# A change to a kernel

A Trainium2 kernel in raw Bass. Each change is traced through the code before it is run; then its result is given, and at the end why.

## The kernel

This version passes the check below. Parts that the changes do not touch are left out, as marked.

~~~python
from contextlib import ExitStack
import concourse.bass as bass
from concourse import mybir
ALU = mybir.AluOpType
ACT = mybir.ActivationFunctionType
AX_X = mybir.AxisListType.X
F32 = mybir.dt.float32
BF16 = mybir.dt.bfloat16
I32 = mybir.dt.int32
P = 128
SEG = 10
SLOT = SEG + 1
# ... lines 13 to 23 left out
def at_least(eng, sem, n):
    if isinstance(n, int) and n <= 0:
        return
    eng.wait_ge(sem, n)
def mamba_moe(nc, x, norm_w, W_in, conv_w, conv_b, W_dt, b_dt, W_B, W_C, A_log, D_param, W_out,
# ... lines 29 to 31 left out
    E, _, F = w1.shape
# ... lines 33 to 36 left out
    NWIN = (NSEG + SPW - 1) // SPW
    TILES = B * GRID // P
    TOK = B * T
    NT = TOK // P
    CAP = (TOK + E - 1) // E
    FC = F // P
    CT = CAP // P
# ... lines 44 to 52 left out
    with ExitStack() as ctx:
        def sb(name, shape, dt=F32):
            return ctx.enter_context(nc.sbuf_tensor(name, shape, dt))
        def sem(name):
            return ctx.enter_context(nc.semaphore(name))
# ... lines 58 to 95 left out
        iota_i = sb("iota_i", [P, P], I32)
# ... lines 97 to 114 left out
        bst2 = sb("bst2", [P, TILES, 6])
        mv2 = sb("mv2", [P, TILES, 2])
# ... lines 117 to 131 left out
        ps = ctx.enter_context(nc.psum_tensor("ps", [P, 8, 512], F32))
        CBANK = (3, 4)
        YB, PA, PB = 5, 6, 7
# ... lines 135 to 182 left out
        op_done = sem("op_done"); x1_done = sem("x1_done"); st2_done = sem("st2_done")
        rstd2_done = sem("rstd2_done"); h2_ready = sem("h2_ready"); h2T_done = sem("h2T_done")
        h2T_ready = sem("h2T_ready"); lg_done = sem("lg_done"); lg_ready = sem("lg_ready")
        stat_step = sem("stat_step"); stat2_step = sem("stat2_step")
# ... lines 187 to 194 left out
        def residual(o):
            return (xx, xnb) if o == NWIN - 1 else (xxr, h2b)
        def place_of(S):
            return S // SPW, S % SPW
        dAf = scr[:]
        hf_ = h[:].rearrange("p r c -> p (r c)")
        NS = E * CT
        def take(area, start, *shape):
            n = 1
            for d in shape:
                n *= d
            flat = area[:, start:start + n]
            names = "abcd"[:len(shape)]
            pat = " ".join(names)
# ... lines 209 to 227 stand in the diff
        AHEAD = 6
        xTs, o = take(z, o, 2, CAP)
        hTs, _ = take(hf_, 0, 2, FC, CAP)
        o = 0
        lga, o = take(dAf, o, NT * E)
# ... lines 233 to 260 stand in the diff
        totp = bst2[:].rearrange("p i c -> p (i c)")[:, 0:E]
        sidx = sb("sidx", [P, NS], I32)
        gidx = sb("gidx", [P, NS], I32)
        PRE, SLOTS, GATES = 0, 6, 7
# ... lines 265 to 271 stand in the diff
        tot_ready = sem("tot_ready"); pre_mm = sem("pre_mm"); pre_read = sem("pre_read")
        hi_ready = sem("hi_ready"); lo_ready = sem("lo_ready"); places_in = sem("places_in")
        gtw_done = sem("gtw_done"); slots_done = sem("slots_done"); gates_done = sem("gates_done")
        gs_ready = sem("gs_ready"); idx_ready = sem("idx_ready")
        xeT_done = sem("xeT_done"); xeT_ready = sem("xeT_ready"); up_done = sem("up_done")
        relu_a = sem("relu_a"); relu_b = sem("relu_b"); down_done = sem("down_done")
        fin_made = sem("fin_made"); xxe_ready = sem("xxe_ready")
        def sp_tail(sp):
            sp.dma_start(lga, lg_d.rearrange("(p k) e -> p (k e)", p=P)).then_inc(ld_lg, 16)
# ... lines 281 to 298 left out
        def pool_tail(pool):
            def gather(e):
                at_least(pool, xin_ready, e - WR + 1)
# ... lines 302 to 305 left out
                                            bass.IndirectOffsetOnAxis(ap=gidx[:, i:i + 1], axis=0),
                                            bounds_check=TOK - 1, oob_is_err=False).then_inc(gathered[e % WR], 16)
            def scatter(e):
                for t in range(CT):
                    i = CT * e + t
                    pool.indirect_dma_start(outr, bass.IndirectOffsetOnAxis(ap=sidx[:, i:i + 1], axis=0),
# ... lines 312 to 318 stand in the diff
                gather(e)
            pool.wait_ge(idx_ready, 2)
            for e in range(E):
                pool.wait_ge(fin_made, e + 1)
                scatter(e)
# ... lines 324 to 339 stand in the diff
                act.copy(xTs[:, q, :], ps[:, q, 0:CAP]).then_inc(xeT_ready, 1)
            def relu(e, q):
                act.wait_ge(up_done, 2 * e + 1)
                at_least(act, down_done, e - 1)
                act.activation(hTs[:, q, 0:2].rearrange("p c s -> p (c s)"), ps[:, 2 + 2 * q, :],
                               ACT.Relu).then_inc(relu_a, 1)
            def keep_xx(e, k):
                at_least(act, fin_made, e - WR + 1)
                act.copy(xxe[:, k], xs[:, k, :, DM:2 * DM]).then_inc(xxe_ready, 1)
            def take_in(e, k, loads):
                act.wait_ge(gathered[k], 16 * CT * loads)
                at_least(act, xeT_done, e - 1)
                act.copy(xin[:, k % 2], xs[:, k, :, 0:DM]).then_inc(xin_ready, 1)
# ... lines 353 to 365 left out
            with act.Fori(0, E // WR - 1) as g:
                for k in range(2, WR + 2):
                    turn_in(WR * g + k + 1, (k + 1) % 2)
                    relu(WR * g + k, k % 2)
                    take_in(WR * g + k + 2, (k + 2) % WR, g + 1 + (k + 2) // WR)
                    keep_xx(WR * g + k + 2, (k + 2) % WR)
# ... lines 372 to 417 stand in the diff
            dve.wait_ge(ex_done, 1)
            step(dve.tensor_reduce(se, v3(ex), AX_X, ALU.add))
            step(dve.reciprocal(gw, se))
            for f in range(3):
# ... lines 422 to 428 stand in the diff
                                     op0=ALU.add, op1=ALU.add).then_inc(idx_ready, 1)
            def relu(e, q):
                dve.wait_ge(up_done, 2 * e + 2)
                at_least(dve, down_done, e - 1)
                dve.tensor_scalar(hTs[:, q, 2:4].rearrange("p c s -> p (c s)"), ps[:, 3 + 2 * q, :], 0.0, None,
                                  ALU.max).then_inc(relu_b, 1)
            def take_out(e, k, before):
# ... lines 436 to 438 left out
                for t in range(CT):
                    ins = dve.scalar_tensor_tensor(out=fin[:, k, t, :], in0=ps[:, 6 + k % 2, t * P:(t + 1) * P],
                                                   scalar=gs[:, bass.ds(CT * e + t, 1)], in1=xxe[:, k, t, :],
                                                   op0=ALU.mult, op1=ALU.add)
# ... lines 443 to 445 left out
            dve.tensor_reduce(gs, ps[:, GATES, 0:3 * NS].rearrange("p (f c) -> p c f", c=NS), AX_X,
                              ALU.add).then_inc(gs_ready, 1)
# ... lines 448 to 463 left out
                if e + 2 < E:
                    relu(e + 2, e % 2)
        def pe_tail(pe):
            pe.wait_ge(tot_ready, 1)
            pe.matmul(ps[:, PRE, 0:E], tri[:], tot, start=True, stop=True).then_inc(pre_mm, 1)
# ... lines 469 to 485 stand in the diff
                pe.wait_ge(xin_ready, e + 1)
                at_least(pe, xeT_ready, e - 1)
                for t in range(CT):
                    ins = pe.transpose(ps[:, k, t * P:(t + 1) * P], xin[:, k, t, :], ident[:])
                ins.then_inc(xeT_done, 1)
# ... lines 491 to 541 left out
        def _(sp):
# ... lines 543 to 547 left out
            sp.dma_start(rs[:], residual_scale.unsqueeze(0).to_broadcast([P, 1])).then_inc(ld_small, 16)
# ... lines 549 to 583 left out
            def spread_b(S):
# ... lines 585 to 587 left out
                sp.dma_start(bb[:, S % RING, :], b_d[w, s].rearrange("(o n) c -> o (n c)", o=1)
                             .to_broadcast([P, NST * BS])).then_inc(ld_bb[S % RING], 16)
# ... lines 590 to 595 left out
            def spread_cp(S):
# ... lines 597 to 599 left out
                sp.dma_start(cc4[:, S % RING, :], c_d[w, s].rearrange("(o n) c -> o (n c)", o=1)
                             .to_broadcast([P, NP * BS])).then_inc(ld_cc[S % RING], 16)
# ... lines 602 to 612 left out
            def store_out(o, n):
                sp.wait_ge(h2_ready, o + 1)
                res, nrm2 = residual(o)
# ... lines 616 to 634 left out
            sp.dma_start(b0b[:].rearrange("p n b -> p (n b)"),
                         b0_d.rearrange("(o n) b -> o (n b)", o=1).to_broadcast([P, NST * B])).then_inc(ld_b0, 16)
# ... lines 637 to 670 left out
        def _(pool):
# ... lines 672 to 676 left out
            def ln_pool(v, part):
# ... lines 678 to 682 left out
                def step(ins):
                    n[0] += 1
                    ins.then_inc(ln_small, 1)
                    pool.wait_ge(ln_small, LNK * (v - 1) + n[0])
                if part == 0:
                    step(pool.tensor_tensor(lnp[:, 6:8, :], mv[:, :, 1].unsqueeze(1).to_broadcast([P, 2, TILES]),
                                            eps2[:], ALU.add))
                    step(pool.tensor_tensor(lnp[:, 0, :], lnp[:, 6, :], neghalf_e[:], ALU.pow))
                elif part == 1:
                    step(pool.tensor_tensor(lnp[:, 1, :], lnp[:, 7, :], neghalf_e[:], ALU.pow))
                    step(pool.tensor_tensor(nmean, mv[:, :, 0], minus4[:], ALU.mult))
                else:
                    step(pool.tensor_tensor(lnp[:, 2:4, :], nmean.unsqueeze(1).to_broadcast([P, 2, TILES]),
                                            lnp[:, 0:2, :], ALU.mult))
                    step(pool.tensor_tensor(a1, lnp[:, 0, :], ones4[:], ALU.add))
            def ln_pool_first():
                pool.wait_ge(ln_stat, 1)
                pool.tensor_tensor(lnp[:, 7, :], mv[:, :, 1], eps2[:, 1, :], ALU.add).then_inc(ln_first, 1)
                pool.tensor_tensor(nmean, mv[:, :, 0], minus4[:], ALU.mult).then_inc(ln_first, 1)
# ... lines 702 to 704 left out
                pool.tensor_tensor(lnp[:, 3, :], nmean, lnp[:, 1, :], ALU.mult).then_inc(ln_first, 1)
                pool.tensor_tensor(lnp[:, 6, :], mv[:, :, 1], eps2[:, 0, :], ALU.add).then_inc(ln_first, 1)
# ... lines 707 to 709 left out
                pool.tensor_tensor(lnp[:, 2, :], nmean, lnp[:, 0, :], ALU.mult).then_inc(ln_first, 1)
                pool.tensor_tensor(a1, lnp[:, 0, :], ones4[:], ALU.add).then_inc(ln_first, 1)
            def make_u(v, hf):
# ... lines 713 to 715 left out
                pool.tensor_tensor(u[:, v % 2, hf, :], dtb[:, v % 2, hf, :], xc[:, v % 3, hf, :],
                                   ALU.mult).then_inc(u_done, 1)
            def products(S, halves=range(H)):
# ... lines 719 to 725 left out
                for hf in halves:
                    us = cols(u[:, w % 2], hf)[:, :, SEG * s + 1:SEG * s + 1 + SEG]
                    for n0 in (0, nn):
                        o = hr[:, hf * RH + n0 * B:hf * RH + (n0 + nn) * B, 1:SLOT]
                        pool.tensor_tensor(
                            o.rearrange("p (n b) t -> p n b t", b=B),
                            us.unsqueeze(1).to_broadcast([P, nn, B, SEG]),
                            bb[:, S % RING, n0 * BS:(n0 + nn) * BS].rearrange("p (n b t) -> p n b t", b=B, t=SEG),
                            ALU.mult).then_inc(bm_done, 1)
            def c_last(S):
# ... lines 736 to 741 left out
                pool.tensor_tensor(m, m, cc4[:, S % RING, :].rearrange("p (r t) -> p r t", t=SEG)[:, :, 0:n]
                                   .unsqueeze(1).to_broadcast([P, H, NP * B, n]),
                                   ALU.mult).then_inc(cp_last if S == LS else cp_done, 1)
            def split_c(v):
                pool.wait_ge(cs_ready, v + 1)
                at_least(pool, st_cd, 16 * PARTS * v)
                for part in range(1, PARTS):
                    src = cs[:, part - 1]
                    pool.tensor_tensor(cs[:, part], src, upper_half(src), ALU.subtract).then_inc(cs_split, 1)
                    pool.wait_ge(cs_split, 2 * v + part)
            def root(k):
                pool.wait_ge(s8_ready, k + 1)
                pool.tensor_tensor(nrm8[:], s8[:], guard8[:], ALU.add).then_inc(nrt_done, 1)
                pool.wait_ge(nrt_done, k + 1)
                pool.tensor_tensor(fac8[:], nrm8[:], neghalf_e[0:B, 0:1], ALU.pow).then_inc(rec_done, 1)
            def out_pool(o):
# ... lines 758 to 763 stand in the diff
                pool.tensor_tensor(nbias2[:], nmean2[:], rstd2[:], ALU.mult).then_inc(rstd2_done, 1)
            pool.wait_ge(const_dve, 1)
            ln_pool_first()
            pool.memset(tri[:], 1.0).then_inc(const_pool, 1)
            pool.wait_ge(const_pool, 3)
            pool.affine_select(out=tri[:], in_=tri[:], compare_op=ALU.is_gt, fill=0.0, base=0,
                               pattern=[[1, P]], channel_multiplier=-1).then_inc(const_pool, 1)
            pool.iota(iota_i[:], [[1, P]], base=0, channel_multiplier=0).then_inc(const_pool, 1)
# ... lines 772 to 777 left out
            root(0)
            products(0, [0])
            make_u(0, 1)
            products(0, [1])
            for S in range(NSEG):
                w, s = place_of(S)
# ... lines 784 to 791 stand in the diff
                    if s == 0 and w > 0:
                        ln_pool(v2, 0)
                    if s == 1:
                        if w == 0:
                            ln_pool(v2, 0)
                    if s == 2:
# ... lines 798 to 801 left out
                if s == 4 and v1 < NWIN:
                    make_u(v1, 0)
                if S + 1 < NSEG:
                    products(S + 1, [0])
                    if s == 3 and 0 <= o < NWIN - 2:
                        out_pool(o)
# ... lines 808 to 813 stand in the diff
        def _(act):
            act.dma_start(win_n, W_in.rearrange("(k p) c -> p k c", p=P)).then_inc(ld_tap, 16)
            act.dma_start(conv_c[:], conv_w.rearrange("(k p) o t -> p k (o t)", p=P)).then_inc(ld_tap, 16)
            act.dma_start(nw[:], norm_w.rearrange("(p o) -> p o", o=1)).then_inc(ld_small, 16)
            act.dma_start(cbh[:], conv_b.rearrange("(k p) -> p k", p=P), allow_slow_non_contiguous=True).then_inc(ld_small, 16)
            act.wait_ge(ld_tap, 32)
            for k in range(TAPS):
                ins = act.activation(nat[:, k, :], win_n[:, 0, :], ACT.Identity, scale=conv_c[:, 0, k:k + 1])
            ins.then_inc(taps_a, 1)
            act.wait_ge(ld_small, 16 * N_SMALL)
            act.activation(asc[:], asc[:], ACT.Tanh, scale=0.1).then_inc(asc_s, 1)
            act.wait_ge(asc_s, 1)
            act.activation(asc[:], asc[:], ACT.Exp, scale=10.0).then_inc(asc_s, 1)
            act.wait_ge(asc_s, 2)
            act.mul(asc[:], asc[:], -1.0 / 16.0).then_inc(asc_s, 1)
            act.activation(rs[:], rs[:], ACT.Tanh, scale=0.5).then_inc(rs_s, 1)
# ... lines 830 to 832 left out
            def evac_xT(v):
                act.wait_ge(xT_done, v + 1)
                at_least(act, g_done, 2 * v)
                act.copy(xnT[:].rearrange("p b t -> p (b t)"), bank(PA)).then_inc(xnT_ready, 1)
            def decay(G):
# ... lines 838 to 841 left out
                elif S == 0:
                    act.wait_ge(tanh_done, 1)
                elif g == 0:
# ... lines 845 to 848 left out
                act.activation(region(G)[:, 0:(r1 - r0) * SLOT].rearrange("p (r c) -> p r c", c=SLOT)[:, :, 1:1 + n],
                               zall[:, r0:r1, SEG * s:SEG * s + n], ACT.Exp, scale=16.0).then_inc(exp_done, 1)
            def square_last(S, part):
# ... lines 852 to 855 left out
                act.activation(sqb[:].rearrange("p (b r) -> p r b", b=B)[:, r0 // B:r1 // B, :],
                               rows(h, S % RING)[:, r0:r1, SEG].rearrange("p (r b) -> p r b", b=B),
                               ACT.Square).then_inc(sq_done, 1)
            def norm_x(v):
                act.wait_ge(ln_small, LNK * v)
                at_least(act, xT_done, v)
                for i in range(TILES):
                    ins = act.activation(xnb[:, i, :], xt[:, i, :], ACT.Identity, scale=lnp[:, 1, i:i + 1],
                                         bias=lnp[:, 3, i:i + 1])
                ins.then_inc(xn_ready, 1)
            def add_norm(v):
                at_least(act, st_xx, 16 * v)
                for i in range(TILES):
                    ins = act.activation(xx[:, i, :], xt[:, i, :], ACT.Identity, scale=lnp[:, 4, i:i + 1],
                                         bias=lnp[:, 2, i:i + 1])
                ins.then_inc(xx_made, 1)
            def silu_x(v, hf):
# ... lines 873 to 876 left out
                src = bankc((PA, PB)[hf])
                act.activation(thx[:, hf, :], src, ACT.Tanh, bias=cbh[:, hf:hf + 1])
                act.activation(xc[:, v % 3, hf, :], src, ACT.Identity, bias=cbh[:, hf:hf + 1]).then_inc(x_read, 1)
# ... lines 880 to 884 left out
            def half_tanh_dt(v, hf):
                at_least(act, u_done, H * (v - 1))
                act.wait_ge(dt_done, 2 * v + hf + 1)
                act.activation(dtb[:, v % 2, hf, :], bankc((PA, PB)[hf]), ACT.Tanh, scale=0.5,
                               bias=bdt[:, hf:hf + 1]).then_inc(dt_read, 1)
            def evac_bc(v):
# ... lines 891 to 895 left out
                act.copy(cs[:, 0].rearrange("p (s b t) -> p b s t", s=SPW, b=B),
# ... lines 897 to 899 left out
                act.copy(bsb[32:32 + NST].rearrange("p s b t -> p b s t"),
                         grp(ps[32:32 + NST, PB, 0:B * COLS])[:, :, 1:COLS]
                         .rearrange("p b (s t) -> p b s t", t=SEG)).then_inc(bsb_ready, 1)
            def log_dt(v):
                act.wait_ge(dt_read, 2 * (v + 1))
                act.activation(dtb[:, v % 2], dtb[:, v % 2], ACT.Ln, scale=-0.5, bias=sgb[:, 0:1]).then_inc(ln_step, 1)
            def clamp_dt(v):
                act.wait_ge(ln_step, v + 1)
                act.activation(dtb[:, v % 2], dtb[:, v % 2], ACT.Tanh, scale=-0.5 / 0.0495,
                               bias=spb[:, 0:1]).then_inc(dt_step, 1)
            def scale_dt(v):
                act.wait_ge(dt_step, 2 * v + 1)
                act.activation(dtb[:, v % 2], dtb[:, v % 2], ACT.Copy, scale=0.0495 / 0.5, bias=0.0505).then_inc(dt_step, 1)
                act.wait_ge(dt_step, 2 * (v + 1))
            def make_h2(o):
                act.wait_ge(rstd2_done, 4 * (o + 1))
                res, nrm2 = residual(o)
# ... lines 917 to 921 left out
                for i in range(TILES):
                    ins = act.activation(nrm2[:, i, :], res[:, i, :], ACT.Identity, scale=rstd2[:, i:i + 1],
                                         bias=nbias2[:, i:i + 1])
                ins.then_inc(h2_ready, 1)
            def evac_h2T(o):
                act.wait_ge(h2T_done, o + 1)
                at_least(act, lg_done, o)
                act.copy(h2T[:].rearrange("p i m -> p (i m)"), bank(PB)).then_inc(h2T_ready, 1)
            def steps_tanh(v, half, k0, k1):
                if v >= NWIN:
                    return
                at_least(act, exp_done, NG * (SPW * (v - 1) + HALF * (half + 1)))
                t0 = half * HALF * SEG
                t1 = t0 + HALF * SEG
                for k in range(k0, k1):
                    hf, n = k // NST, k % NST
                    ins = act.activation(zrow[:, k, :, t0:t1],
                                         dtb[:, v % 2, hf, :].rearrange("p (b c) -> p b c", b=B)[:, :, 1 + t0:1 + t1],
                                         ACT.Tanh, scale=asc[:, hf, n:n + 1])
                if k1 == H * NST:
                    ins.then_inc(tanh_done, 1)
                elif v == 0 and half == 0:
# ... lines 944 to 946 left out
            act.activation(wT[:, 4:8, :].rearrange("p k c -> p (k c)"), bank(1), ACT.Identity,
                           scale=nwh[:, 0:1]).then_inc(w_x1, 1)
            act.wait_ge(wtr_done, 3)
            act.activation(wT[:, 8:10, :].rearrange("p k c -> p (k c)"), ps[:, 2, 0:2 * P], ACT.Identity, scale=nwh[:, 0:1])
            act.copy(wT[:, 10:12, :].rearrange("p k c -> p (k c)"), ps[:, 2, 2 * P:4 * P])
            evac_xT(0)
            act.wait_ge(wtr_done, 4)
            act.copy(wT[:, 12:16, :].rearrange("p k c -> p (k c)"), bank(3)).then_inc(w_rest, 1)
            act.wait_ge(wtr_done, 5)
            act.copy(wT[:, 16:18, :].rearrange("p k c -> p (k c)"), ps[:, 4, 0:2 * P]).then_inc(w_out, 1)
# ... lines 957 to 970 left out
            for S in range(NSEG):
                w, s = place_of(S)
                v1, v2, o = w + 1, w + 2, w - 1
                prep, ln, out_ = v1 < NWIN, v2 < NWIN, o >= 0
# ... lines 975 to 983 left out
                elif s == 1:
# ... lines 985 to 987 left out
                elif s == 2:
# ... lines 989 to 993 left out
                elif s == 3:
# ... lines 995 to 1000 left out
                elif s == 4:
                    if out_:
                        make_h2(o)
                elif s == 5:
# ... lines 1005 to 1009 left out
                elif s == 0:
                    steps_tanh(w, 1, 9, 10)
                elif s == 1:
                    steps_tanh(w, 1, 22, 23)
                elif s == 2:
                    steps_tanh(w, 1, 29, 30)
                elif s == 3:
                    steps_tanh(v1, 0, 1, 3)
                elif s == 4:
                    steps_tanh(v1, 0, 14, 15)
                elif s == 5:
# ... lines 1021 to 1031 left out
                if s == (3 if w == NWIN - 1 else 4) and out_:
# ... lines 1033 to 1038 left out
                elif s == 0:
                    steps_tanh(w, 1, 10, 22)
                elif s == 1:
# ... lines 1042 to 1047 left out
                elif s == 2:
# ... lines 1049 to 1056 left out
                elif s == 3:
                    steps_tanh(v1, 0, 3, 14)
                elif s == 4:
# ... lines 1060 to 1062 left out
                elif s == 5:
# ... lines 1064 to 1068 left out
        def _(dve):
# ... lines 1070 to 1079 left out
            dve.memset(guard8[:], (1e-8 / MAX_NORM) ** 2)
            dve.memset(spb[:], -0.0505 * 0.5 / 0.0495)
            dve.memset(sgb[:], 0.5 + 2.0 ** -24)
            dve.memset(ones_w[:], 1.0)
            dve.memset(ones_b[:], 1.0)
            dve.wait_ge(const_dve, 4)
# ... lines 1086 to 1098 stand in the diff
            def ln_in(v):
                src, ready, count = ((xt, ld_x0, 64), (xxr, ld_x1, 32), (xt, ld_x, 32 * (v - 1)))[min(v, 2)]
                ln_stats(v, src, bst, mv, ready, count, stat_step, ln_stat)
            def norm_x(v):
                src = (xt, xxr)[v]
                if v == 0:
# ... lines 1105 to 1108 left out
                for i in range(TILES):
                    ins = dve.tensor_scalar(xnb[:, i, :], src[:, i, :], lnp[:, 1, i:i + 1], lnp[:, 3, i:i + 1],
                                            ALU.mult, ALU.add)
                ins.then_inc(xn_ready, 1)
            def add_norm(v):
                src = (xt, xxr)[v]
# ... lines 1115 to 1117 left out
                for i in range(TILES):
                    ins = dve.tensor_scalar(xx[:, i, :], src[:, i, :], lnp[:, 4, i:i + 1], lnp[:, 2, i:i + 1],
                                            ALU.mult, ALU.add)
# ... lines 1121 to 1132 left out
            def scale_dt():
                dve.wait_ge(dt_step, 1)
                dve.tensor_scalar(dtb[:, 0], dtb[:, 0], 0.0495 / 0.5, 0.0505, ALU.mult, ALU.add).then_inc(dt_step, 1)
            def make_xc(v, hf):
                dve.wait_ge(x_read, 2 * v + hf + 1)
                dve.scalar_tensor_tensor(out=xc[:, v % 3, hf, :], in0=thx[:, hf, :], scalar=1.0,
                                         in1=xc[:, v % 3, hf, :], op0=ALU.add, op1=ALU.mult).then_inc(xc_ready, 1)
            def make_gate(v, hf):
                dve.wait_ge(tg_done, 2 * v + hf + 1)
                dve.scalar_tensor_tensor(out=sgn[:, v % 2, hf, :], in0=sgn[:, v % 2, hf, :], scalar=1.0,
                                         in1=bankc((PA, PB)[hf]), op0=ALU.add, op1=ALU.mult).then_inc(sg_made, 1)
            def take_norm(k):
                dve.wait_ge(nrm_done, k + 1)
                dve.tensor_reduce(s8[:], ps[0:B, YB, NCOL:NCOL + H * NST], AX_X, ALU.add).then_inc(s8_ready, 1)
            def restart(k, last):
                dve.wait_ge(fac_done, k + 1)
                at_least(dve, y_done, k - RING + 1)
                dve.scalar_tensor_tensor(
                    out=rows(h, k % RING)[:, :, 0].rearrange("p (r b) -> p r b", b=B),
                    in0=ps[:, YB, FCOL:FCOL + B].unsqueeze(1).to_broadcast([P, H * NST, B]), scalar=1.0,
                    in1=last.rearrange("p (r b) -> p r b", b=B), op0=ALU.min, op1=ALU.mult).then_inc(h0_ready, 1)
            def gate_y(S):
# ... lines 1155 to 1159 left out
                dve.tensor_tensor(
# ... lines 1161 to 1163 left out
                    ALU.mult).then_inc(yg_done, 1)
            def scan(S, g):
# ... lines 1166 to 1172 left out
                dve.tensor_tensor_scan(hs, region(G)[:, 0:(r1 - r0) * SLOT], hs, 0.0, ALU.mult, ALU.add).then_inc(gscan, 1)
            def last_step():
# ... lines 1175 to 1177 left out
                for g in range(NG):
# ... lines 1179 to 1181 left out
                    dve.tensor_tensor(sqb[:, r0:r1], hr[:, r0:r1, 0],
                                      region(G)[:, 0:(r1 - r0) * SLOT].rearrange("p (r c) -> p r c", c=SLOT)[:, :, 1],
                                      ALU.mult).then_inc(gscan, 1)
                dve.wait_ge(gscan, NG * NSEG)
                dve.wait_ge(bm_done, 4 * NSEG)
                dve.tensor_tensor(hr[:, :, 1], hr[:, :, 1], sqb[:], ALU.add).then_inc(last_done, 1)
            def last_y():
# ... lines 1189 to 1197 left out
                for hf in range(H):
                    ins = dve.tensor_reduce(yl[:, hf], hr[:, hf, :, 0:n, :], AX_X, ALU.add)
                ins.then_inc(last_done, 1)
                dve.wait_ge(last_done, 2)
                for hf in range(H):
                    ins = dve.scalar_tensor_tensor(out=yl[:, hf], in0=xl[:, hf], scalar=dpar[:, hf:hf + 1], in1=yl[:, hf],
                                                   op0=ALU.mult, op1=ALU.add)
                ins.then_inc(last_done, 1)
                dve.wait_ge(last_done, 3)
                for hf in range(H):
                    ins = dve.tensor_tensor(yg[:, w % 2, hf, :, 3 + SEG * s:3 + SEG * s + n], yl[:, hf], sl[:, hf], ALU.mult)
                ins.then_inc(yg_done, 1)
            def c_mult(S, j, n0, n1):
# ... lines 1211 to 1217 left out
                dve.tensor_tensor(m, m, ps[:, bk, c0:c0 + (n1 - n0) * BS].rearrange("p (r t) -> p r t", t=SEG)[:, :, 0:n]
                                  .unsqueeze(1).to_broadcast([P, H, (n1 - n0) * B, n]),
                                  ALU.mult).then_inc(cm_done, 2 if (n0, n1) == CGRP[j] else 1)
            def add_out(o):
                dve.wait_ge(op_done, o + 1)
                res = residual(o)[0]
                if res is xxr:
                    dve.wait_ge(ld_xx, 16 * (o + 1))
                else:
                    dve.wait_ge(xx_made, NWIN)
                dve.scalar_tensor_tensor(out=res[:].rearrange("p i m -> p (i m)"), in0=bank(PA), scalar=rs[:, 0:1],
# ... lines 1229 to 1235 stand in the diff
                bk, c0 = (YB, LCOL) if o < NWIN - 2 else (PB, 0)
                dve.tensor_copy(lgb[:].rearrange("p i e -> p (i e)"), ps[:, bk, c0:c0 + TILES * E]).then_inc(lg_ready, 1)
            dve.wait_ge(const_dve, 2)
            ln_in(0)
            dve.wait_ge(ld_tap, 32)
            for k in range(TAPS):
                ins = dve.tensor_scalar(nat[:, TAPS + k, :], win_n[:, 1, :], conv_c[:, 1, k:k + 1], None, ALU.mult)
            ins.then_inc(taps_v, 1)
            dve.wait_ge(ld_small, 16 * N_SMALL)
            dve.tensor_scalar(nwh[:], nw[:], 0.5 * (1.0 + EPS_RMS) ** -0.5, None, ALU.mult).then_inc(nwh_s, 1)
# ... lines 1246 to 1248 left out
            dve.tensor_scalar(wT[:, 0:4, :].rearrange("p k c -> p (k c)"), bank(0), nwh[:, 0:1], None,
                              ALU.mult).then_inc(w_x0, 1)
# ... lines 1251 to 1253 left out
            dve.tensor_scalar(rs[:], rs[:], 0.25, 0.25, ALU.mult, ALU.add).then_inc(rs_s, 1)
            dve.wait_ge(const_pool, 2)
            for hf in range(H):
                dve.tensor_scalar(diag_d[:, hf, :], ident[:], dpar[:, hf:hf + 1], None, ALU.mult).then_inc(rs_s, 1)
# ... lines 1258 to 1274 left out
            dve.tensor_tensor(u0[:], dtb[:, 0].rearrange("p h (b c) -> p (h b) c", b=B)[:, :, 0],
                              xc[:, 0].rearrange("p h (b c) -> p (h b) c", b=B)[:, :, 0], ALU.mult).then_inc(pre_done, 1)
            dve.wait_ge(pre_done, 1)
            dve.wait_ge(ld_b0, 16)
            for hf in range(H):
                dve.tensor_tensor(rows(h, 2)[:, hf * RH:(hf + 1) * RH, 1].rearrange("p (n b) -> p n b", b=B),
                                  u0[:, hf * B:(hf + 1) * B].unsqueeze(1).to_broadcast([P, NST, B]),
                                  b0b[:], ALU.mult).then_inc(pre_done, 1)
            dve.wait_ge(pre_done, 3)
            h_first = rows(h, 2)[:, :, 1]
            dve.tensor_tensor(sqb[:].rearrange("p (b r) -> p r b", b=B), h_first.rearrange("p (r b) -> p r b", b=B),
                              h_first.rearrange("p (r b) -> p r b", b=B), ALU.mult).then_inc(sq_done, 1)
# ... lines 1287 to 1290 left out
            for S in range(NSEG):
                w, s = place_of(S)
                v1, v2, o = w + 1, w + 2, w - 1
                prep, out_ = v1 < NWIN, o >= 0
                last = S + 1 == NSEG
                if last:
                    last_step()
# ... lines 1298 to 1303 stand in the diff
                if s == 3 and 0 <= o < NWIN - 2:
                    out_stats(o)
                scan(S, 1)
                if S == 0:
                    ln_in(2)
                scan(S, 2)
# ... lines 1310 to 1314 left out
                if s == 5 and out_:
                    evac_lg(o)
                c_mult(S, 0, 0, 4)
                take_norm(S + 1)
                c_mult(S, 0, 4, 6)
                n0 = 6
                if S == 0:
# ... lines 1322 to 1331 stand in the diff
                    ln_in(w + 3)
                elif s == 5 and v2 < NWIN:
                    make_xc(v2, 0)
                else:
                    c_mult(S, 1, 6, 8)
                    n0 = 8
                c_mult(S, 1, n0, CP0)
                restart(S + 1, rows(h, S % RING)[:, :, SEG])
                if S == 0:
                    make_xc(1, 1)
# ... lines 1342 to 1349 stand in the diff
            def turn_w(k, src):
                return pe.transpose(ps[:, k // 4, (k % 4) * P:(k % 4 + 1) * P], src, ident[:])
            def turn_weights():
                pe.wait_ge(taps_a, 1)
                for k in range(4):
                    ins = turn_w(k, nat[:, k, :])
# ... lines 1356 to 1371 left out
            def turn_x(v):
# ... lines 1373 to 1377 left out
                elif v > 1:
# ... lines 1379 to 1382 left out
            def project_x(v, hf, k0=0, k1=TAPS):
                if k0 == 0:
# ... lines 1385 to 1391 left out
                for k in range(k0, k1):
                    ins = pe.matmul(bankc((PA, PB)[hf]), wT[:, hf * TAPS + k, :], xnT[:, :, k:k + COLS],
                                    start=(k == 0), stop=(k == TAPS - 1))
                if k1 == TAPS:
                    ins.then_inc(xh_done, 1)
            def project_gate(v, hf):
                if hf == 0:
                    at_least(pe, x1_done, v - 1)
                    pe.wait_ge(dt_read, 2 * v + 1)
                elif v == 0:
# ... lines 1402 to 1422 left out
            def project_out(o):
                if o == NWIN - 1:
                    pe.wait_ge(yg_done, NSEG)
                    pe.wait_ge(x1_done, o)
                else:
                    pe.wait_ge(yg_done, SPW * (o + 1))
                    if o + 2 < NWIN:
                        pe.wait_ge(dt_read, 2 * (o + 2) + 1)
                    else:
                        pe.wait_ge(sg_made, 2 * (o + 1) + 1)
                for i in range(TILES):
                    for hf in range(H):
                        ins = pe.matmul(ps[:, PA, i * P:(i + 1) * P],
                                        yg[:, o % 2, hf].rearrange("p b t -> p (b t)")[:, i * P:(i + 1) * P],
                                        wT[:, 16 + hf, :], start=(hf == 0), stop=(hf == H - 1))
                ins.then_inc(op_done, 1)
            def turn_h2(o):
                pe.wait_ge(h2_ready, o + 1)
# ... lines 1441 to 1445 left out
                for i in range(TILES):
                    ins = pe.transpose(ps[:, PB, i * P:(i + 1) * P], residual(o)[1][:, i, :], ident[:])
# ... lines 1448 to 1468 left out
            def norm_spread(k):
                pe.wait_ge(rec_done, k + 1)
                pe.matmul(ps[:, YB, FCOL:FCOL + B], fac8[:, 0:1].to_broadcast([B, P]), ident[0:B, 0:B],
# ... lines 1472 to 1526 left out
            for done in (cs_ready, bsb_ready, b0_ready):
                pe.wait_ge(done, 1)
            pe.wait_ge(rs_s, 4)
            for S in range(NSEG):
                w, s = place_of(S)
                v1, v2, o = w + 1, w + 2, w - 1
                prep, ln, out_ = v1 < NWIN, v2 < NWIN, o >= 0
                last = S + 1 == NSEG
                if last:
# ... lines 1536 to 1543 stand in the diff
                    route(o, S)
                if S > 0:
                    sum_y(S - 1)
                spread_c(S, 0)
                if s == 1 or w == NWIN - 1:
                    spread_c(S, 1)
# ... lines 1550 to 1552 left out
                if s == 2 and out_:
                    project_out(o)
                if s == 3 and ln:
                    turn_x(v2)
                if s == 4 and out_:
# ... lines 1558 to 1620 left out
~~~

## The check

Each version is built for the chip and then run in the instruction-level simulator with its race detector on. The run must end, and the outputs must be finite and agree with the reference within bounds. A version can fail by a data race, a semaphore race, a deadlock, NaN or inf, wrong values, a read of memory that it has not written, or a refusal by the build. The simulator fills memory that was never written with NaN and refuses most reads of bytes that still belong to an earlier tile.

## Change 1, to the kernel above

~~~diff
--- before.py
+++ after.py
@@ -209,19 +209,23 @@
             sizes = {c: d for c, d in zip(names, shape)}
             return (flat if len(shape) == 1 else flat.rearrange(f"p ({pat}) -> p {pat}", **sizes)), start + n
         WR = 4
-        LOCH, LOACT = 4, 8
+        LOP = 2
         o = 0
         w1s, o = take(z, o, 2, F)
         w2s, o = take(z, o, 2, FC, DM)
         xin, o = take(z, o, 2, CT, DM)
         ohlo, o = take(z, o, NT * P // 2)
-        ohlo = ohlo.bitcast(BF16).rearrange("p (k c) -> p k c", c=P)
+        ohlo = ohlo.bitcast(BF16).rearrange("p (l k) -> p l k", k=NT)
+        iofull, o = take(z, o, NT * P // 2)
+        iofull = iofull.bitcast(BF16).rearrange("p (l k) -> p l k", k=NT)
+        iot, o = take(z, o, NT * NS // 2)
+        iot = iot.bitcast(BF16).rearrange("p (c k) -> p c k", k=NT)
         ohhi, o = take(z, o, NT * NS // 2)
-        ohhi = ohhi.bitcast(BF16).rearrange("p (k c) -> p k c", c=NS)
+        ohhi = ohhi.bitcast(BF16).rearrange("p (c k) -> p c k", k=NT)
         idw, o = take(z, o, NT * NS)
         idw = idw.bitcast(BF16).rearrange("p (k f c) -> p k f c", f=2, c=NS)
         gtw, o = take(z, o, NT * NS * 3 // 2)
-        gtw = gtw.bitcast(BF16).rearrange("p (k f c) -> p k f c", f=3, c=NS)
+        gtw = gtw.bitcast(BF16).rearrange("p (f c k) -> p f c k", f=3, c=NS)
         xs, o = take(z, o, WR, CT, 2 * DM)
         fin, o = take(z, o, WR, CT, DM)
         xxe, o = take(z, o, WR, CT, DM)
@@ -233,28 +237,30 @@
         em, o = take(dAf, o, NT * E)
         ex, o = take(dAf, o, NT * E)
         cand, o = take(dAf, o, NT * E)
-        ohe, o = take(dAf, o, NT * E)
-        dist = dAf[:, 0:LOACT * P].rearrange("p (k c) -> p k c", c=P)
+        def half(o, n):
+            t, o = take(dAf, o, n // 2)
+            return t.bitcast(BF16), o
+        ohe, o = half(o, NT * E)
+        eq, o = half(o, NT * E)
+        pick, o = half(o, NT * E)
+        iomk, o = half(o, NT * E)
+        iome, o = half(o, NT * E)
         cum, o = take(dAf, o, NT * E)
         keep, o = take(dAf, o, NT * E)
         mx, o = take(dAf, o, NT)
-        im, o = take(dAf, o, NT)
+        im, o = half(o, NT)
         loc, o = take(dAf, o, NT)
         upper, o = take(dAf, o, NT)
-        tile_no, o = take(dAf, o, NT)
-        lo, o = take(dAf, o, NT)
+        tile_no, o = half(o, NT)
+        lo, o = half(o, NT)
         se, o = take(dAf, o, NT)
         gw, o = take(dAf, o, NT)
         part1, o = take(dAf, o, 1)
-        place, o = take(dAf, o, NT)
+        place, o = half(o, NT)
         held, o = take(dAf, o, NS)
         gparts, o = take(dAf, o, 3 * NT // 2)
         gparts = gparts.bitcast(BF16).rearrange("p (f k) -> p f k", f=3)
         iol, o = take(dAf, o, P)
-        iolb, o = take(dAf, o, P // 2)
-        iolb = iolb.bitcast(BF16)
-        iot, o = take(dAf, o, NS)
-        iom, o = take(dAf, o, E)
         empty, o = take(dAf, o, NS)
         gs, o = take(dAf, o, NS)
         tot = bst[:].rearrange("p i c -> p (i c)")[:, 0:E]
@@ -265,7 +271,7 @@
         ld_lg = sem("ld_lg")
         ld_w1 = [sem(f"ld_w1{k}") for k in range(2)]
         ld_w2 = [sem(f"ld_w2{k}") for k in range(2)]
-        xin_ready = sem("xin_ready"); dist_done = sem("dist_done"); lo_act = sem("lo_act")
+        xin_ready = sem("xin_ready"); iol_ready = sem("iol_ready"); full_ready = sem("full_ready")
         gathered = [sem(f"gathered{k}") for k in range(WR)]
         scattered = [sem(f"scattered{k}") for k in range(WR)]
         rt = sem("rt"); em_ready = sem("em_ready"); ex_done = sem("ex_done")
@@ -312,7 +318,8 @@
                                             fin[:, e % WR, t, :], None,
                                             bounds_check=TOK - 1, oob_is_err=False).then_inc(scattered[e % WR], 16)
             pool.wait_ge(hi_ready, 1)
-            pool.tensor_tensor(idw[:, :, 1, :], ohhi, place.unsqueeze(2).to_broadcast([P, NT, NS]), ALU.mult).then_inc(places_in, 1)
+            pool.tensor_tensor(idw[:, :, 1, :].rearrange("p k c -> p c k"), ohhi,
+                               place.unsqueeze(1).to_broadcast([P, NS, NT]), ALU.mult).then_inc(places_in, 1)
             pool.wait_ge(st_x1, 96 * NWIN)
             pool.wait_ge(idx_ready, 1)
             for e in range(AHEAD):
@@ -324,16 +331,12 @@
                 if e + AHEAD < E:
                     gather(e + AHEAD)
         def act_tail(act):
+            act.wait_ge(iol_ready, 1)
+            act.copy(iofull, iol.unsqueeze(2).to_broadcast([P, P, NT])).then_inc(full_ready, 1)
             act.wait_ge(em_ready, 1)
             act.activation(ex, em, ACT.Exp).then_inc(ex_done, 1)
             act.wait_ge(hi_ready, 1)
-            act.activation(idw[:, :, 0, :], ohhi, ACT.Identity, scale=part1).then_inc(hi_ready, 1)
-            act.wait_ge(ex_done, 1)
-            for k in range(LOACT):
-                ins = act.activation(dist[:, k, :], iol, ACT.Square, scale=-1.0, bias=lo[:, NT - LOACT + k:NT - LOACT + k + 1])
-            ins.then_inc(dist_done, 1)
-            act.wait_ge(dist_done, 1)
-            act.activation(ohlo[:, NT - LOACT:NT, :], dist, ACT.Exp, scale=-200.0).then_inc(lo_act, 1)
+            act.activation(idw[:, :, 0, :].rearrange("p k c -> p c k"), ohhi, ACT.Identity, scale=part1).then_inc(hi_ready, 1)
             def turn_in(e, q):
                 act.wait_ge(xeT_done, e + 1)
                 at_least(act, up_done, 2 * (e - 1))
@@ -372,46 +375,53 @@
             turn_in(E - 1, 1)
             relu(E - 2, 0)
             relu(E - 1, 1)
-        def dve_tail(dve):
-            v3 = lambda t: t.rearrange("p (k e) -> p k e", e=E)
-            e3 = lambda t: t.rearrange("p (e k) -> p e k", k=NT)
-            n = [0]
+        def route_step(dve, n):
             def step(ins):
                 n[0] += 1
                 ins.then_inc(rt, 1)
                 dve.wait_ge(rt, n[0])
+            return step
+        def route_consts(dve, n):
+            step = route_step(dve, n)
             dve.tensor_copy(part1, sidx[:, 0:1])
             dve.memset(keep, 1.0)
-            step(dve.tensor_copy(iol, iota_i[:]))
-            dve.tensor_copy(iolb, iol)
-            dve.tensor_scalar(iot, iol[:, 0:NS], float(-NS), None, ALU.add)
-            dve.tensor_scalar(iom, iol[:, 0:E], float(-E), None, ALU.add)
+            dve.tensor_copy(iol, iota_i[:]).then_inc(iol_ready, 1)
+            dve.wait_ge(iol_ready, 1)
+            step(dve.memset(keep.rearrange("p (e k) -> p e k", k=NT)[:, :, 0], 0.0))
+            dve.tensor_scalar(iomk.rearrange("p (k e) -> p k e", e=E), iol[:, 0:E].unsqueeze(1).to_broadcast([P, NT, E]),
+                              float(-E), None, ALU.add)
+            dve.tensor_scalar(iome.rearrange("p (e k) -> p e k", k=NT), iol[:, 0:E].unsqueeze(2).to_broadcast([P, E, NT]),
+                              float(-E), None, ALU.add)
             dve.tensor_copy(place, iol[:, 0:NT])
-            step(dve.memset(e3(keep)[:, :, 0], 0.0))
+            step(dve.tensor_scalar(iot, iol[:, 0:NS].unsqueeze(2).to_broadcast([P, NS, NT]), float(-NS), None, ALU.add))
+        def dve_tail(dve, n):
+            v3 = lambda t: t.rearrange("p (k e) -> p k e", e=E)
+            e3 = lambda t: t.rearrange("p (e k) -> p e k", k=NT)
+            step = route_step(dve, n)
             dve.wait_ge(ld_lg, 16)
             step(dve.tensor_reduce(mx, v3(lga), AX_X, ALU.max))
-            dve.tensor_tensor(v3(em), v3(lga), mx.unsqueeze(2).to_broadcast([P, NT, E]), ALU.subtract).then_inc(em_ready, 1)
-            dve.wait_ge(em_ready, 1)
-            step(dve.scalar_tensor_tensor(out=v3(cand), in0=v3(em), scalar=0.0, in1=iom.unsqueeze(1).to_broadcast([P, NT, E]),
-                                          op0=ALU.is_equal, op1=ALU.mult))
-            step(dve.tensor_reduce(im, v3(cand), AX_X, ALU.min))
-            step(dve.tensor_tensor(e3(ohe), iom.unsqueeze(2).to_broadcast([P, E, NT]),
-                                   im.unsqueeze(1).to_broadcast([P, E, NT]), ALU.is_equal))
+            step(dve.tensor_tensor(v3(eq), v3(lga), mx.unsqueeze(2).to_broadcast([P, NT, E]), ALU.is_equal))
+            step(dve.tensor_tensor(pick, eq, iomk, ALU.mult))
+            step(dve.tensor_reduce(im, v3(pick), AX_X, ALU.min))
+            step(dve.tensor_tensor(e3(ohe), e3(iome), im.unsqueeze(1).to_broadcast([P, E, NT]), ALU.is_equal))
             step(dve.tensor_tensor_scan(cum, keep, ohe, 0.0, ALU.mult, ALU.add))
             dve.tensor_copy(tot, e3(cum)[:, :, NT - 1]).then_inc(tot_ready, 1)
+            dve.tensor_tensor(v3(em), v3(lga), mx.unsqueeze(2).to_broadcast([P, NT, E]), ALU.subtract).then_inc(em_ready, 1)
             dve.wait_ge(pre_mm, 1)
             dve.tensor_scalar(totp, ps[:, PRE, 0:E], -1.0, None, ALU.add).then_inc(pre_read, 1)
             dve.wait_ge(pre_read, 1)
             step(dve.tensor_tensor(e3(cand), e3(cum), totp.unsqueeze(2).to_broadcast([P, E, NT]), ALU.add))
-            step(dve.tensor_tensor(cum, cand, ohe, ALU.mult))
-            step(dve.tensor_reduce(loc, cum.rearrange("p (e k) -> p k e", k=NT), AX_X, ALU.add))
+            step(dve.tensor_tensor(v3(cum).rearrange("p k e -> p e k"), e3(cand), e3(ohe), ALU.mult))
+            step(dve.tensor_reduce(loc, v3(cum), AX_X, ALU.add))
             step(dve.tensor_scalar(upper, loc, float(P), None, ALU.is_ge))
             dve.scalar_tensor_tensor(out=tile_no, in0=im, scalar=float(CT), in1=upper, op0=ALU.mult, op1=ALU.add)
             step(dve.scalar_tensor_tensor(out=lo, in0=upper, scalar=float(-P), in1=loc, op0=ALU.mult, op1=ALU.add))
-            dve.tensor_tensor(ohhi, iot.unsqueeze(1).to_broadcast([P, NT, NS]),
-                              tile_no.unsqueeze(2).to_broadcast([P, NT, NS]), ALU.is_equal).then_inc(hi_ready, 1)
-            for k in range(NT - LOACT):
-                dve.tensor_scalar(ohlo[:, k, :], iolb, lo[:, k:k + 1], None, ALU.is_equal).then_inc(lo_ready, 1)
+            dve.tensor_tensor(ohhi, iot, tile_no.unsqueeze(1).to_broadcast([P, NS, NT]), ALU.is_equal).then_inc(hi_ready, 1)
+            dve.wait_ge(full_ready, 1)
+            for q in range(LOP):
+                k0, k1 = q * NT // LOP, (q + 1) * NT // LOP
+                dve.tensor_tensor(ohlo[:, :, k0:k1], iofull[:, :, k0:k1], lo[:, k0:k1].unsqueeze(1).to_broadcast([P, P, k1 - k0]),
+                                  ALU.is_equal).then_inc(lo_ready, 1)
             dve.wait_ge(slots_done, 1)
             step(dve.tensor_reduce(held, ps[:, SLOTS, 0:2 * NS].rearrange("p (f c) -> p c f", c=NS), AX_X, ALU.add))
             dve.tensor_scalar(gidx[:], held, float(-NT), 0.0, ALU.add, ALU.max).then_inc(idx_ready, 1)
@@ -422,7 +432,7 @@
                 step(dve.tensor_copy(gparts[:, f, :], gw))
                 if f < 2:
                     step(dve.tensor_tensor(gw, gw, gparts[:, f, :], ALU.subtract))
-                dve.tensor_tensor(gtw[:, :, f, :], ohhi, gparts[:, f, :].unsqueeze(2).to_broadcast([P, NT, NS]),
+                dve.tensor_tensor(gtw[:, f], ohhi, gparts[:, f, :].unsqueeze(1).to_broadcast([P, NS, NT]),
                                   ALU.mult).then_inc(gtw_done, 1)
             step(dve.tensor_scalar(empty, held, 0.5, NO_TOKEN, ALU.is_lt, ALU.mult))
             dve.scalar_tensor_tensor(out=sidx[:], in0=held, scalar=float(-NT), in1=empty,
@@ -469,17 +479,15 @@
             pe.wait_ge(hi_ready, 2)
             pe.wait_ge(places_in, 1)
             for k in range(NT):
-                if k % (NT // LOCH) == 0:
-                    pe.wait_ge(lo_ready, min(k + NT // LOCH, NT - LOACT))
-                if k == NT - LOACT:
-                    pe.wait_ge(lo_act, 1)
-                ins = pe.matmul(ps[:, SLOTS, 0:2 * NS], ohlo[:, k, :], idw[:, k].rearrange("p f c -> p (f c)"),
+                if k % (NT // LOP) == 0:
+                    pe.wait_ge(lo_ready, k // (NT // LOP) + 1)
+                ins = pe.matmul(ps[:, SLOTS, 0:2 * NS], ohlo[:, :, k], idw[:, k].rearrange("p f c -> p (f c)"),
                                 start=(k == 0), stop=(k == NT - 1))
             ins.then_inc(slots_done, 1)
             def gates():
                 pe.wait_ge(gtw_done, 3)
                 for k in range(NT):
-                    ins = pe.matmul(ps[:, GATES, 0:3 * NS], ohlo[:, k, :], gtw[:, k].rearrange("p f c -> p (f c)"),
+                    ins = pe.matmul(ps[:, GATES, 0:3 * NS], ohlo[:, :, k], gtw[:, :, :, k].rearrange("p f c -> p (f c)"),
                                     start=(k == 0), stop=(k == NT - 1))
                 ins.then_inc(gates_done, 1)
             def turn(e, k):
@@ -758,6 +766,7 @@
                 pool.wait_ge(st2_done, o + 1)
                 pool.tensor_tensor(ve2[:], mv2[:, :, 1], eps_ln, ALU.add).then_inc(rstd2_done, 1)
                 pool.tensor_tensor(nmean2[:], mv2[:, :, 0], minus4[:], ALU.mult).then_inc(rstd2_done, 1)
+                at_least(pool, h2_ready, o)
                 pool.wait_ge(rstd2_done, 4 * o + 1)
                 pool.tensor_tensor(rstd2[:], ve2[:], neghalf_e[:], ALU.pow).then_inc(rstd2_done, 1)
                 pool.wait_ge(rstd2_done, 4 * o + 3)
@@ -784,8 +793,6 @@
                 v1, v2, o = w + 1, w + 2, w - 1
                 if S > 0:
                     c_last(S - 1)
-                if s == 3 and w == NWIN - 1:
-                    out_pool(o)
                 if s == 5 and v1 < NWIN:
                     make_u(v1, 1)
                 if v2 < NWIN:
@@ -808,6 +815,7 @@
                     products(S + 1, [1])
                     root(S + 1)
             c_last(NSEG - 1)
+            out_pool(NWIN - 2)
             out_pool(NWIN - 1)
             pool_tail(pool)
         @block.scalar
@@ -1086,13 +1094,14 @@
             dve.memset(bass.AP(tensor=sel[:].tensor, offset=sel[:].offset, ap=[sel[:].ap[0], [B + 1, B]]),
                        1.0 / MAX_NORM ** 2)
             dve.memset(cdg[:], 0.0).then_inc(const_dve, 1)
-            def ln_stats(v, src, b6, m2, ready, count, step, done):
+            def ln_stats(v, src, b6, m2, ready, count, step, done, read=0):
                 dve.wait_ge(ready, count)
                 for i in range(TILES):
                     ins = dve.bn_stats(b6[:, i, :], src[:, i, :])
                 ins.then_inc(step, 1)
                 dve.wait_ge(step, v + 1)
                 dve.memset(pad[:], 0.0)
+                at_least(dve, rstd2_done, read)
                 for i in range(TILES):
                     ins = dve.bn_aggr(m2[:, i, :], b6[:, i, :])
                 ins.then_inc(done, 1)
@@ -1229,7 +1238,7 @@
                                          in1=res[:].rearrange("p i m -> p (i m)"), op0=ALU.mult,
                                          op1=ALU.add).then_inc(x1_done, 1)
             def out_stats(o):
-                ln_stats(o, residual(o)[0], bst2, mv2, x1_done, o + 1, stat2_step, st2_done)
+                ln_stats(o, residual(o)[0], bst2, mv2, x1_done, o + 1, stat2_step, st2_done, 4 * o)
             def evac_lg(o):
                 dve.wait_ge(lg_done, o + 1)
                 at_least(dve, st_lg, 32 * o)
@@ -1298,6 +1307,8 @@
                     c_mult(S, 0, 0, 6)
                     c_mult(S, 1, 6, CP0)
                     last_y()
+                    add_out(o)
+                    out_stats(o)
                     gate_y(S - 1)
                     continue
                 scan(S, 0)
@@ -1322,10 +1333,8 @@
                     make_xc(1, 0)
                 elif s == 0 and prep:
                     make_xc(v1, 1)
-                elif s == 2 and out_:
+                elif s == 2 and out_ and w < NWIN - 1:
                     add_out(o)
-                    if w == NWIN - 1:
-                        out_stats(o)
                 elif s == 3 and prep:
                     make_gate(v1, 1)
                 elif s == 4 and w + 3 < NWIN:
@@ -1342,8 +1351,10 @@
             add_out(NWIN - 1)
             out_stats(NWIN - 1)
             evac_lg(NWIN - 2)
+            steps_of_routing = [0]
+            route_consts(dve, steps_of_routing)
             evac_lg(NWIN - 1)
-            dve_tail(dve)
+            dve_tail(dve, steps_of_routing)
         @block.tensor
         def _(pe):
             pe.wait_ge(const_pool, 2)
@@ -1536,8 +1547,8 @@
                     spread_c(S, 0)
                     spread_c(S, 1)
                     sum_y(S - 1)
+                    project_out(NWIN - 1)
                     turn_h2(o)
-                    project_out(NWIN - 1)
                     route(o, S)
                     continue
                 if s == 5 and out_:
~~~

### Trace

1. The diff, in order.
- Layout: in `z`, `ohlo`, `ohhi` and `gtw` become k-innermost, and `iofull` and `iot` are added. In `dAf`, `ohe`, `eq`, `pick`, `iomk`, `iome`, `im`, `tile_no`, `lo` and `place` are BF16; `dist`, `iolb` and `iom` go.
- Semaphores: `iol_ready` and `full_ready` replace `dist_done` and `lo_act`.
- Pool and ACT tails: permuted `idw` writes; ACT builds `iofull` and drops its Square/Exp one-hots.
- DVE tail: constants move to `route_consts`, called before `evac_lg(NWIN - 1)`; argmax, location and one-hot code is rewritten.
- PE: waits on `lo_ready` 1 and 2; strided `ohlo[:, :, k]` and `gtw[:, :, :, k]`.
- Output norm: `h2_ready` wait in `out_pool`, `rstd2_done` wait in `ln_stats`, `out_pool(NWIN-2)` after the Pool loop, `add_out(NWIN-2)`/`out_stats(NWIN-2)` after `last_y`, PE `project_out(NWIN-1)` before `turn_h2`.

2. Space. `relu` sends one 512-word bank to `hTs[:, q, 0:2]`, so CAP = 256 and CT = 2. `take_norm` and the 6-row c groups suit B = 8, NST = 16. Taking T = 512, E = 16 gives NT = 32, NS = 32. `z`: 1024 + 1024 + 512 + 2048 (`ohlo`) + 2048 (`iofull`) + 512 + 512 + 1024 + 1536 + 2048 + 1024 + 1024 + 512 = 14848 words. A `zall` of 256 rows by 60 columns holds 15360 words. `dAf` grows from about 4257 to about 4849 words. The size of `scr` is left out, so that total cannot be set against a limit.

3. Are the BF16 values exact? `iomk` and `iome` hold -16..-1, `im` the same. `tile_no` = 2·im + upper lies in -32..-1 or narrower, matching `iot` = c - 32. `place` is 0..31. `lo` is 0..127 for kept tokens. For an overflowing token `lo` is 128 or more, and rounding keeps it at 128 or more, so it matches none of 0..127. The values hold.

4. Argmax by hand. `eq` is k-major, `iomk` is k-major, so the flat product `pick` pairs correctly; min over e gives first index minus 16. `ohe` is written e-major from e-major `iome`. `keep` is zeroed at k = 0 for each e, so the scan restarts per expert. `tot` takes `e3(cum)[:, :, NT - 1]`. Later `v3(cum).rearrange("p k e -> p e k")` stores (e, k) at k·E + e, and `v3(cum)` reduces over e. The layout agrees. The write follows `tot`'s read of `cum` on the same engine, with the `pre_read` wait and the `cand` step between. `im` is a BF16 minimum: does a low-precision check object? A minimum accumulates no rounding; the builder's exact test is not printed, so a small doubt stays.

5. New names: who writes before the first read? `iol` is written, `iol_ready` reaches 1, and DVE waits on it before `iomk`, `iome`, `place` and `iot`. ACT waits the same semaphore before `act.copy(iofull, ...)`. DVE waits `full_ready` before `ohlo`. The last constant is a `step`, so rt goes to 2 and the shared list carries the count into `dve_tail`, whose first step waits 3. `n[0]` is consistent because both closures use the one list. `em` now follows `tot`, and ACT waits `em_ready`; DVE waits `ex_done` later.

6. Is `scr` or `z` still in use when `route_consts` writes? By then `last_step` has waited `gscan` for `NG * NSEG`, and the scans follow ACT's exponentials, which read `zall` and write `region(G)`. `evac_lg(NWIN - 2)` lies still later. ACT's own `iofull` write follows its own reads. Other aliases of `scr` lie in omitted lines; nothing printed conflicts.

7. One-hot split. q = 0 writes k 0..15, `lo_ready` 1; q = 1 writes 16..31, value 2. PE at k = 0 waits 1, at k = 16 waits 2; k = 15 reads column 15, finished. DVE writes columns 16..31 while PE reads 0..15: interleaved but disjoint bytes. A checker that compared only bounding ranges would object, yet `idw` planes 0 and 1 were already written by ACT and Pool in interleaved form without ordering, and that version passes. `gates()` waits `gtw_done` 3, which follows both halves.

8. Operands. `ohlo[:, :, k]` is a 128-column operand with step 32, within the range the Trainium skill gives for fast weight load (up to 1,024 elements). `gtw[:, :, :, k]` has steps NS·NT and NT, so (f c) merges. `idw[:, k]` stays contiguous. Pool touches only SBUF. All DVE pairs start at partition 0. `hi_ready` still counts DVE 1 then ACT 2, and `places_in` remains separate.

9. Deadlock in the last segment? PE runs `spread_c`, `sum_y(S-1)`, then `project_out(NWIN-1)`, waiting `yg_done` NSEG and `x1_done` NWIN-1. DVE supplies these by `last_y`, `add_out(NWIN-2)`, `out_stats`, `gate_y(S-1)`. `add_out(NWIN-2)` needs `op_done` NWIN-1, from `project_out(o)` at s == 2 of the last window, already issued. `out_stats(NWIN-2)` waits `rstd2_done` 4·(NWIN-2), from `out_pool(NWIN-3)` at s == 3 of the window before. None waits on `turn_h2`. Bank PA is overwritten only after `x1_done`.

10. Then Pool: `c_last(NSEG-1)`, `out_pool(NWIN-2)` with `h2_ready` NWIN-2 from `make_h2(NWIN-3)`. ACT makes `h2`, PE turns it and routes. DVE's `out_stats(NWIN-1)` waits `rstd2_done` 4·(NWIN-1), which that Pool call gives. `out_pool(NWIN-1)` waits `st2_done` NWIN, and overwrites `rstd2` only after `h2_ready` NWIN-1. Thus `mv2`, `nmean2` and `rstd2` are each protected. If ACT's `make_h2(NWIN-2)` stood ahead of work `last_y` needs, a cycle would form. ACT's order in that segment is partly omitted; the printed lines place no such work after it.

11. Forecast: a pass. The riskiest new access is the strided `ohlo` read against the second DVE half, closed by `pe.wait_ge(lo_ready, k // (NT // LOP) + 1)`. Remaining doubts are the unseen size of `scr`, the BF16 minimum and the omitted ACT order.

Verdict before the run: it passes the check (chance of passing: 73 in 100).

### Result

The version passed the check.

## Why change 1 passed

A near version failed with a data race:

~~~text
RaceCondition: Single-core race (core 0)
WRITE(mv2) without proper synchronization with prior op READ(mv2) which is Pool instruction #496, but this WRITE is only synchronized with Pool instructions through #495.
Prior Instruction I-2137 :  PL TensorTensor wait:S[st2_done]>=8 out=[dt.float32@ve2_set:[[4, 128], [1, 4]]] in=[dt.float32@mv2_set+1:[[8, 128], [2, 4]], dt.float32@eps2_set:[[8, 128], [1, 4]]] op=AluOpType.add  update:S[rstd2_done]++1
Current Instruction I-6478 : DVE BNStatsAggregate out=[dt.float32@mv2_set:[[8, 128], [1, 2]]] in=[dt.float32@bst2_set:[[24, 128], [1, 6]]] 
~~~

From that version to this one:

~~~diff
--- before.py
+++ after.py
@@ -767,4 +767,5 @@
                 pool.tensor_tensor(ve2[:], mv2[:, :, 1], eps_ln, ALU.add).then_inc(rstd2_done, 1)
                 pool.tensor_tensor(nmean2[:], mv2[:, :, 0], minus4[:], ALU.mult).then_inc(rstd2_done, 1)
+                at_least(pool, h2_ready, o)
                 pool.wait_ge(rstd2_done, 4 * o + 1)
                 pool.tensor_tensor(rstd2[:], ve2[:], neghalf_e[:], ALU.pow).then_inc(rstd2_done, 1)
@@ -1094,5 +1095,5 @@
                        1.0 / MAX_NORM ** 2)
             dve.memset(cdg[:], 0.0).then_inc(const_dve, 1)
-            def ln_stats(v, src, b6, m2, ready, count, step, done):
+            def ln_stats(v, src, b6, m2, ready, count, step, done, read=0):
                 dve.wait_ge(ready, count)
                 for i in range(TILES):
@@ -1101,4 +1102,5 @@
                 dve.wait_ge(step, v + 1)
                 dve.memset(pad[:], 0.0)
+                at_least(dve, rstd2_done, read)
                 for i in range(TILES):
                     ins = dve.bn_aggr(m2[:, i, :], b6[:, i, :])
@@ -1237,5 +1239,5 @@
                                          op1=ALU.add).then_inc(x1_done, 1)
             def out_stats(o):
-                ln_stats(o, residual(o)[0], bst2, mv2, x1_done, o + 1, stat2_step, st2_done)
+                ln_stats(o, residual(o)[0], bst2, mv2, x1_done, o + 1, stat2_step, st2_done, 4 * o)
             def evac_lg(o):
                 dve.wait_ge(lg_done, o + 1)
~~~

The place most easily broken is the output norm, now that `out_stats(NWIN - 2)` and `out_stats(NWIN - 1)` run close together on DVE while `out_pool(NWIN - 2)` waits until after `c_last(NSEG - 1)`. DVE's `bn_aggr` rewrites `mv2`, which Pool's `ve2` and `nmean2` instructions read.

The near version had no wait that holds this rewrite until those reads are done. Its message names the pair: Pool's `ve2` TensorTensor, waiting `st2_done>=8`, reads `mv2`; a DVE BNStatsAggregate writes it, synchronized with Pool only through the instruction before. `st2_done>=8` is `o + 1` with o = 7, so the writer is likely a `bn_aggr` of o = 8.

Here `at_least(dve, rstd2_done, read)` with `read` = `4 * o` stands before `bn_aggr`. Each `out_pool` makes four increments, `ve2` and `nmean2` among them, so 4·8 = 32 needs all four of o = 7. The rule, from the message: a write must be ordered after every earlier read of the same bytes on another engine.

The Pool line `at_least(pool, h2_ready, o)` likewise holds `rstd2` and `nbias2` until `make_h2(o - 1)` has read them; the message names no such pair. In the old code `out_pool(NWIN - 2)` came at `s == 3` of the last window, ahead of later Pool work that DVE depended on, which likely ordered the pair.

The trace in hindsight. Step 10 decided it: `rstd2_done` 4·(NWIN-1) covers `mv2`, and `h2_ready` covers `rstd2`. No step's numbers fail outright, but some need a remark. Step 11 also named the strided `ohlo` read as the riskiest new access, while the near version failed on `mv2`. Step 2, "Taking T = 512, E = 16 gives NT = 32", assumes shapes not printed; its sum of 14848 is right for the areas listed. Step 10, "`mv2`, `nmean2` and `rstd2` are each protected", is true, but `nmean2` by the DVE and Pool chain: `rstd2_done` at `4 * o + 3` precedes its reader, and `st2_done` o + 1 follows `rstd2_done` 4·o. Steps 6, 9 and 10 leaned on left-out lines. The pass settles the `scr` size, the BF16 minimum and the ACT order for the simulator; a chip run was not run.

To carry over. When two uses of one single-buffered statistic are moved closer together across engines, check that the second write waits on a count covering the first use's last read, as `rstd2_done` at `4 * o` does here.
